# A change to a kernel

A Trainium2 kernel in raw Bass. Each change is traced through the code before it is run; then its result is given, and at the end why.

## The inputs

From the reference program:

~~~python
kernel_name = 'mk_adj_resnorm_d4_adj_r2_21c3e9'
~~~

The reference program's inputs, by name, type and shape:

~~~text
x: float32 [8192, 128]
adj: int32 [8192, 8192]
L0_gnn_a: float32 [256, 1]
L1_gnn_W_fc: float32 [128, 128]
L1_gnn_b_fc: float32 [128]
L1_gnn_w_att: float32 [256]
L1_gnn_b_att: float32 []
L2_gnn_W_w: float32 [128, 128]
L2_gnn_W_b: float32 [128]
L2_gnn_a: float32 [256, 1]
L3_gnn_W: float32 [128, 128]
L3_gnn_a: float32 [256, 1]
~~~

## The kernel

This version passes the check below. Parts that the changes do not touch are left out, as marked.

~~~python
from contextlib import ExitStack
import concourse.bass as bass
from concourse import mybir
P = 128
D = 128
TILES = 4
W = TILES * P
CHUNKS = 8
PB = 2 * CHUNKS
PCOLS = PB * P
RING = 8
QB = 4
QUADS = PB // QB
LAYERS = 4
AHEAD = 1
SLOPE = [0.01, None, 0.2, 0.2]
EPS = 1e-5
KAPPA = 8.0
CAP = 78.0
VC = D + 1
DL = D - 1
ALU = mybir.AluOpType
ACT = mybir.ActivationFunctionType
AX = mybir.AxisListType
# ... lines 25 to 27 left out
U8 = mybir.dt.uint8
U16 = mybir.dt.uint16
I32 = mybir.dt.int32
RMAX = bass.bass_isa.ReduceOp.max
class Chain:
    def __init__(self, engine, semaphore):
        self.engine, self.semaphore, self.at = engine, semaphore, 0
    def then(self, instruction):
        instruction.then_inc(self.semaphore, 1)
        self.at = self.at + 1
        self.engine.wait_ge(self.semaphore, self.at)
def gat4(nc, x, adj, a0, w1, b1, a1, w2, b2, a2, w3, a3, out):
    N = x.shape[0]
    NB = N // P
    S = NB // TILES
    PARTS = NB // PB
    NC = NB // 2
    TAIL = [6, 6, 6, 9]
    with ExitStack() as ctx:
        def sb(name, shape, dt, stack=ctx):
            return stack.enter_context(nc.sbuf_tensor(name, shape, dt))
        def sem(name):
            return ctx.enter_context(nc.semaphore(name))
        X = sb("X", [P, NB, D], F32)
        mask = sb("mask", [P, PARTS, TILES * PCOLS], U8)
        ident = sb("ident", [P, P], F32)
        ones = sb("ones", [P, P], F32)
        zeros = sb("zeros", [P, W], BF16)
        Wl = {1: sb("W1", [P, D], F32), 2: sb("W2", [P, D], F32), 3: sb("W3", [P, D], F32)}
        acol = {l: sb(f"acol{l}", [P, 2], F32) for l in (1, 2, 3)}
        arows = {l: sb(f"arows{l}", [P, 2, D], F32) for l in (1, 2, 3)}
        Wnat = {l: sb(f"Wnat{l}", [P, VC], F32) for l in (1, 2, 3)}
        bias_rows = {1: sb("bias1", [P, D], F32), 2: sb("bias2", [P, D], F32)}
        bcol = sb("bcol", [P, 1], F32)
        bdot = sb("bdot", [P, 2], F32)
        beta = sb("beta", [P, 1], F32)
        scores = sb("scores", [P, NB, 2], F32)
        tcol = sb("tcol", [P, NB], F32)
# ... lines 66 to 68 left out
        w_low = sb("w_low", [P, NB], F32)
        ones_r = sb("ones_r", [P, P], F32R)
        tpart = sb("tpart", [P, 1], F32)
        tmax = sb("tmax", [P, 1], F32)
        sbias = sb("sbias", [P, 1], F32)
        ccol = sb("ccol", [P, NB], F32)
        vcol = sb("vcol", [P, NB], F32)
        xsums = sb("xsums", [P, TILES, D], F32)
        xtot = sb("xtot", [P, 1], F32)
        xrows = sb("xrows", [P, P], F32)
        mean = sb("mean", [P, D], F32)
# ... lines 80 to 82 left out
        G = sb("G", [P, TILES, D], F32)
        Z = sb("Z", [P, TILES, D], F32)
# ... lines 85 to 91 left out
        Xnew = sb("Xnew", [P, TILES, D], F32)
        aggr = sb("aggr", [P, W], F32)
        with ExitStack() as stack:
# ... lines 95 to 98 left out
            avec = sb("avec", [P, 2, P], F32, stack)
            WT = sb("WT", [P, D], F32, stack)
            bcols = sb("bcols", [P, P], F32, stack)
            adj_in = sb("adj_in", [P, TILES, PCOLS], I32, stack)
            bytes_in = sb("bytes_in", [P, TILES, PCOLS], U8, stack)
# ... lines 104 to 114 left out
        ps = ctx.enter_context(nc.psum_tensor("ps", [P, 8, 512], F32))
        scratch = nc.dram_tensor("mask_scratch", (S, PARTS, P, TILES * PCOLS), U8, kind="Internal").ap()
        x_loaded = [sem(f"x_loaded{k}") for k in range(4)]
# ... lines 118 to 122 left out
        ident_zeroed = sem("ident_zeroed")
        ident_made = sem("ident_made")
        fills_made = sem("fills_made")
        w_turned = sem("w_turned")
        w_turn_kept = sem("w_turn_kept")
        avec_made = sem("avec_made")
        arows_summed = sem("arows_summed")
        arows_kept = sem("arows_kept")
        bias_scored = sem("bias_scored")
        wnat_made = sem("wnat_made")
        piece_positive = sem("piece_positive")
        piece_compared = sem("piece_compared")
        piece_signed = sem("piece_signed")
        piece_turned = sem("piece_turned")
        piece_kept = sem("piece_kept")
        pair_made = sem("pair_made")
# ... lines 139 to 153 left out
        x_new = sem("x_new")
        x_kept = sem("x_kept")
        scored = sem("scored")
        x_added = sem("x_added")
        tpart_made = sem("tpart_made")
        tmax_made = sem("tmax_made")
        exponents_made = sem("exponents_made")
        exps_made = sem("exps_made")
        xsums_zeroed = sem("xsums_zeroed")
        x_summed = sem("x_summed")
        xrows_made = sem("xrows_made")
        mean_summed = sem("mean_summed")
        mean_kept = sem("mean_kept")
# ... lines 167 to 170 left out
        y0_more = sem("y0_more")
# ... lines 172 to 179 left out
        w_spread = sem("w_spread")
        w_kept = sem("w_kept")
        vec_step = sem("vec_step")
        dve_waited = sem("dve_waited")
        act_waited = sem("act_waited")
        sp_waited = sem("sp_waited")
        x_v = x.rearrange("(c p b) d -> p c (b d)", p=P, b=QB)
# ... lines 187 to 192 left out
        def sums0(slot):
            return ps[:, bass.ds(2 * slot, 2), :].rearrange("p k (t e) -> p (k t) e", t=2)
        def sumsT(slot):
            return ps[:, bass.ds(slot, 1), :].rearrange("p k i -> p (k i)")
        NAT = ps[:, 2:4, :].rearrange("p k (t e) -> p (k t) e", t=2)
        X_SUM = ps[:, 3, 0:1]
        def mean_bank(l):
            return 4 if l else 0
        def mean_of(l):
            return ps[:, mean_bank(l), 0:D] if l else mean[:, :]
        HAS_S = (0, 2, 3)
# ... lines 204 to 212 left out
        def w_count(l, s):
            return s_before[l] + s
        def split_count(l, s, c):
            return ((l - 2) * S + s) * NC + c
# ... lines 217 to 220 left out
        def _(sp):
            def load_piece(s, m, t):
                g = s * PARTS + m
                if not (isinstance(g, int) and g == 0):
                    if t == TILES - 1:
                        sp.wait_ge(piece_signed, g)
                    else:
                        sp.wait_ge(piece_compared, (g - 1) * (TILES - 1) + t + 1)
                sp.dma_start(adj_in[:, t, :], adj_v[s, t, m]).then_inc(adj_loaded[t], 16)
            xq = NB // QB // 4
            for k in range(4):
# ... lines 232 to 235 left out
            def superblock0(s, last):
                for m in range(PARTS):
                    for t in range(TILES):
                        if m + 1 < PARTS:
                            load_piece(s, m + 1, t)
                        elif not last:
                            load_piece(s + 1, 0, t)
                    sp.wait_ge(piece_kept, TILES * (s * PARTS + m + 1))
                    sp.sem_inc(sp_waited, 1)
                    sp.dma_start(scratch[s, m].bitcast(I32), words[:, m, :]).then_inc(mask_saved[m], 16)
            with sp.Fori(0, S - 1) as s:
                superblock0(s, False)
            superblock0(S - 1, True)
            def load_part(l, s, m):
# ... lines 250 to 263 left out
        def _(pool):
# ... lines 265 to 270 left out
            def norm(l, s):
                pool.wait_ge(moments_made, 2 * (l * S + s + 1))
                nc.gpsimd.tensor_tensor(rstd[:, :], spread[:, :], power[:, :], ALU.pow).then_inc(rstd_made, 1)
                pool.wait_ge(rstd_made, l * S + s + 1)
                nc.gpsimd.tensor_tensor(shift[:, :], minus[:, :], rstd[:, :], ALU.mult).then_inc(norm_ready, 1)
            def low_w(n, columns):
                pool.wait_ge(w_high_made, n + 1)
                nc.gpsimd.tensor_tensor(w_low[:, columns], wcol[:, columns], w_high[:, columns].bitcast(F32),
                                        ALU.subtract).then_inc(w_low_made, 1)
            def add_x(l, s, rows):
                n = (l + 1) * S + s
                pool.wait_ge(x_added, n) if not (isinstance(n, int) and n == 0) else None
                nc.gpsimd.tensor_tensor(xsums[:, :, :], xsums[:, :, :], rows, ALU.add).then_inc(x_added, 1)
            def add_new(l, s):
                pool.wait_ge(x_new, l * S + s + 1)
                add_x(l, s, Xnew[:, :, :])
            def zero_sums(l):
                pool.wait_ge(x_summed, l + 1)
                nc.gpsimd.memset(xsums[:, :, :], 0.0).then_inc(xsums_zeroed, 1)
                pool.wait_ge(xsums_zeroed, l + 2)
            def low_weights(l, s, c):
                pool.wait_ge(high_made, split_count(l, s, c + 1))
                nc.gpsimd.tensor_tensor(split_lo[:, c % RING, :], split[:, c % RING, :],
                                        split_hi[:, c % RING, :].bitcast(F32), ALU.subtract).then_inc(low_made, 1)
# ... lines 295 to 310 left out
                        norm(l, s - 1)
                    if c == 3 * CHUNKS and not first and l < LAYERS - 1:
                        add_new(l, s - 1)
            nc.gpsimd.memset(xsums[:, :, :], 0.0).then_inc(xsums_zeroed, 1)
            pool.wait_ge(xsums_zeroed, 1)
            def add_input(q):
                pool.wait_ge(x_loaded[4 * q // S], 16)
                add_x(-1, q, X[:, TILES * q:TILES * (q + 1), :])
            for q in range(S // 2):
                add_input(q)
            for l in range(LAYERS):
                pool.wait_ge(tpart_made, l + 1)
                nc.gpsimd.partition_all_reduce(tmax[:, :], tpart[:, :], P, RMAX).then_inc(tmax_made, 1)
                if l == 0:
                    low_w(0, slice(0, TILES))
                elif l > 1:
                    low_w(S + l - 2, slice(0, NB))
                if l:
                    for q in range(S if l == 1 else AHEAD):
                        low_values(l, q)
                if l == 0:
                    for q in range(S // 2, S):
                        add_input(q)
                    for m in range(1, PARTS):
                        pool.wait_ge(exps_made, 1)
                        b = slice(PB * m, PB * (m + 1))
                        nc.gpsimd.tensor_tensor(
                            y[:, b, 0:D], X[:, b, :],
                            vcol[:, b].rearrange("p (q a) -> p q a", a=1).broadcast_to([P, PB, D]),
                            ALU.mult).then_inc(y0_more, 1)
                if l < LAYERS - 1:
                    zero_sums(l)
                if l == 0:
# ... lines 344 to 363 left out
        def _(act):
# ... lines 365 to 376 left out
                act.dma_start(bcol[:, :], b2.rearrange("(d a) -> d a", a=1)).then_inc(consts_loaded, 16)
            for l, w in ((1, w1), (2, w2), (3, w3)):
                act.dma_start(Wnat[l][:, 0:D], w[DL:D, :].broadcast_to([P, D])).then_inc(consts_loaded, 16)
            def sign_piece(s, m):
                g = s * PARTS + m
                t = TILES - 1
                act.wait_ge(adj_loaded[t], 16 * (g + 1))
                nc.scalar.activation(adj_in[:, t, :].bitcast(F32), adj_in[:, t, :], ACT.Relu)\
                    .then_inc(piece_positive, 1)
                if not (isinstance(g, int) and g == 0):
                    act.wait_ge(piece_turned, TILES * g)
                act.wait_ge(piece_positive, g + 1)
                nc.scalar.activation(bytes_in[:, t, :], adj_in[:, t, :].bitcast(F32), ACT.Sign)\
                    .then_inc(piece_signed, 1)
            def keep_piece(s, m, t):
                n = (s * PARTS + m) * TILES + t
                act.wait_ge(piece_turned, n + 1)
                if t == 0 and not (isinstance(s, int) and s == 0):
                    act.wait_ge(pair_made, ((s - 1) * PARTS + m + 1) * CHUNKS)
                    act.wait_ge(mask_saved[m], 16 * s)
                nc.scalar.activation(halves[:, m, t, :], ps[:, 4 + t, :].bitcast(U16), ACT.Copy)\
                    .then_inc(piece_kept, 1)
# ... lines 399 to 440 left out
            def between(l):
                if l:
                    act.wait_ge(x_kept, 16 * (l * S + 1))
                act.wait_ge(exponents_made, l + 1)
                if l != 1:
                    nc.scalar.activation(ccol[:, :], ccol[:, :], ACT.Exp)
                    if l:
                        nc.scalar.activation(wcol[:, :], wcol[:, :], ACT.Exp, scale=1.0 - SLOPE[l])\
                            .then_inc(w_made, 1)
                        act.wait_ge(w_made, S + l - 1)
                        nc.scalar.activation(w_high[:, :], wcol[:, :], ACT.Copy).then_inc(w_high_made, 1)
                nc.scalar.activation(vcol[:, :], vcol[:, :], ACT.Exp).then_inc(exps_made, 1)
                act.wait_ge(exps_made, l + 1)
                if l in HAS_S:
                    make_diag(l, 0)
                if l == 0:
                    nc.scalar.activation(y[:, :, D], vcol[:, :], ACT.Copy).then_inc(y0_made, 1)
                if l == 0:
                    keep_w(l, 0)
                if l == 0:
                    sign_piece(0, 0)
                    for t in range(TILES):
                        keep_piece(0, 0, t)
                if l == 0:
                    act.wait_ge(mean_summed, 1)
                    nc.scalar.activation(mean[:, :], ps[:, mean_bank(0), 0:D], ACT.Copy).then_inc(mean_kept, 1)
                    sign_piece(0, 1)
                    return
                for q in range(S if l == 1 else AHEAD):
                    high_values(l, q)
# ... lines 471 to 479 left out
            def normalise(l, s):
                act.wait_ge(norm_ready, l * S + s + 1)
                if l < LAYERS - 1:
                    act.wait_ge(scored, (l + 1) * S + s)
                    act.wait_ge(x_added, (l + 1) * S + s)
                act.wait_ge(x_kept, 16 * (l * S + s + 1))
                for t in range(TILES):
                    last = nc.scalar.activation(Xnew[:, t, :], Z[:, t, :], ACT.Identity,
# ... lines 488 to 492 left out
                else:
                    act.dma_start(out_v[s], Xnew[:, :, :].rearrange("p b d -> p (b d)"))\
                        .then_inc(x_kept, 16)
            def superblock0(s, first, last):
                for m in range(PARTS):
                    if m + 1 < PARTS or not last:
                        for t in range(TILES):
                            keep_piece(s if m + 1 < PARTS else s + 1, (m + 1) % PARTS, t)
                    if m + 2 < PARTS or not last:
                        sign_piece(s if m + 2 < PARTS else s + 1, (m + 2) % PARTS)
                    if m == 1 and not last:
                        make_diag(0, s + 1)
                    if m == 2 and not last:
                        keep_w(0, s + 1)
                    if m == 1 and not first:
                        normalise(0, s - 1)
# ... lines 509 to 551 left out
        def _(pe):
            pe.sem_inc(pair_free, RING)
            def turn_piece(s, m, t):
                g = s * PARTS + m
                if t == TILES - 1:
                    pe.wait_ge(piece_signed, g + 1)
                else:
                    pe.wait_ge(piece_compared, g * (TILES - 1) + t + 1)
                if not (isinstance(g, int) and g == 0):
                    pe.wait_ge(piece_kept, (g - 1) * TILES + t + 1)
                for c in range(QUADS):
                    last = pe.transpose(ps[:, 4 + t, c * P:(c + 1) * P],
                                        bytes32[:, t, c * P:(c + 1) * P], ident[:, :])
                last.then_inc(piece_turned, 1)
            pe.wait_ge(ident_made, 1)
            def make_constants():
                pe.wait_ge(consts_loaded, 16 * 12)
                for l in (1, 2, 3):
                    if l > 1:
                        pe.wait_ge(w_turn_kept, l - 1)
                    pe.transpose(ps[:, 2, 0:P], Wl[l][:, :], ident[:, :]).then_inc(w_turned, 1)
                    pe.wait_ge(w_turn_kept, l)
                    pe.wait_ge(avec_made, 2 * l)
                    if l > 1:
                        pe.wait_ge(arows_kept, l - 1)
                    for h in range(2):
                        pe.matmul(ps[:, 1, h * D:(h + 1) * D], avec[:, h, :], WT[:, :], start=True, stop=True)\
                            .then_inc(arows_summed, 1)
                pe.wait_ge(fills_made, 3)
                pe.matmul(ps[:, 0, 0:2], bcols[:, :], acol[2][:, :], start=True, stop=True).then_inc(bias_scored, 1)
                pe.wait_ge(arows_kept, 3)
            def spread_w(l, s):
                n = w_count(l, s)
                pe.wait_ge(diag_made, n + 1)
                if l == 0 and not (isinstance(n, int) and n == 0):
                    pe.wait_ge(w_kept, n)
                if isinstance(n, int) and n == 0:
                    pe.wait_ge(ones_cast, 1)
                for part in range(2):
                    last = pe.matmul(w_sums(l, s), ones_r[:, :],
                                     w_diag[:, part, :, :].rearrange("p t i -> p (t i)"),
                                     start=part == 0, stop=part == 1)
                last.then_inc(w_spread, 1)
            def between(l):
                if l == 0:
                    spread_w(0, 0)
                    for t in range(TILES - 1):
                        turn_piece(0, 0, t)
                    pe.wait_ge(w_kept, 1)
                    make_constants()
                    turn_piece(0, 0, TILES - 1)
                pe.wait_ge(x_added, (l + 1) * S)
                for t in range(TILES):
                    last = pe.matmul(X_SUM, xsums[:, t, :], ones[:, 0:1], start=t == 0, stop=t == TILES - 1)
                last.then_inc(x_summed, 1)
                pe.wait_ge(xrows_made, l + 1)
                if l == 1:
                    pe.wait_ge(piece_kept, TILES * PARTS * S)
                of_mean = pe.matmul(ps[:, mean_bank(l), 0:D], xrows[:, :], Wl[l][:, :] if l else ident[:, :],
                                    start=True, stop=l not in bias_rows)
                if l in bias_rows:
                    of_mean = pe.matmul(ps[:, mean_bank(l), 0:D], ident[:, :], bias_rows[l][:, :],
                                        start=False, stop=True)
                of_mean.then_inc(mean_summed, 1)
                if l > 1:
                    spread_w(l, 0)
                if l == 0:
                    pe.wait_ge(y0_made, 2)
                    pe.wait_ge(mean_kept, 1)
            def superblock0(s, slot, first, last):
                if not (isinstance(s, int) and s < 2):
                    pe.wait_ge(scored, S + s - 1)
                for k in range(2):
                    pe.matmul(sums0(slot)[:, 2 * k:2 * k + 2, 0:VC], zeros[:, 0:P], zeros[:, 0:2 * VC],
                              start=True, stop=False, skip_group_check=True)
                for m in range(PARTS):
                    end = m == PARTS - 1
                    if first and m:
                        pe.wait_ge(y0_more, m)
                    for c in range(CHUNKS):
                        pe.wait_ge(pair_made, s * NC + CHUNKS * m + c + 1)
                        for b in range(2):
                            for t in range(TILES):
                                mm = pe.matmul(sums0(slot)[:, t, 0:VC], pair[:, c % RING, b, t * P:(t + 1) * P],
                                               y[:, PB * m + 2 * c + b, :], start=False,
                                               stop=end and c == CHUNKS - 1 and b == 1, skip_group_check=True)
                        mm.then_inc(pair_free, 1)
                        if m == 3 and c == 0 and not last:
                            pe.wait_ge(w_kept, s + 2)
                        if c < TILES and (not end or not last):
                            turn_piece(s if not end else s + 1, (m + 1) % PARTS, c)
                        if m == 2 and c == CHUNKS - 1 and not last:
                            pe.wait_ge(piece_kept, TILES * (s * PARTS + 3) + 1)
                            spread_w(0, s + 1)
            def natural_sums(l, s):
                pe.wait_ge(aggr_kept, (l - 1) * S + s + 1)
                if not (isinstance(s, int) and s == 0 and l == 1):
                    pe.wait_ge(sums_read, l * S + s)
# ... lines 650 to 704 left out
        def _(dve):
            chain = Chain(dve, vec_step)
            nc.vector.memset(ones[:, :], 1.0).then_inc(fills_made, 1)
            nc.vector.memset(zeros[:, :], 0.0).then_inc(fills_made, 1)
            dve.wait_ge(fills_made, 1)
            nc.vector.tensor_copy(ones_r[:, :], ones[:, :]).then_inc(ones_cast, 1)
            def compare_piece(s, m, t):
                g = s * PARTS + m
                dve.wait_ge(adj_loaded[t], 16 * (g + 1))
                if not (isinstance(g, int) and g == 0):
                    dve.wait_ge(piece_turned, (g - 1) * TILES + t + 1)
                nc.vector.tensor_scalar(bytes_in[:, t, :], adj_in[:, t, :], 0.0, None, ALU.is_gt)\
                    .then_inc(piece_compared, 1)
            def score_rows(l, s, t, rows, which=None):
                if t == 0 and not (isinstance(s, int) and s == 0 and l == 0):
                    dve.wait_ge(scored, l * S + s)
# ... lines 721 to 739 left out
                                            tmax[:, 0:1], CAP / (1.0 - SLOPE[0]), ALU.add, ALU.min)\
                        .then_inc(w_asked, 1)
            def make_constants():
                dve.wait_ge(consts_loaded, 16 * 12)
                dve.wait_ge(fills_made, 2)
                nc.vector.tensor_scalar(bcols[:, :], ones[:, :], bcol[:, 0:1], None, ALU.mult).then_inc(fills_made, 1)
                nc.vector.memset(beta[:, :], 0.0).then_inc(fills_made, 1)
                for l in (1, 2, 3):
                    dve.wait_ge(w_turned, l)
                    if l > 1:
                        dve.wait_ge(arows_summed, 2 * (l - 1))
                    nc.vector.tensor_copy(WT[:, :], ps[:, 2, 0:P]).then_inc(w_turn_kept, 1)
                    for h in range(2):
                        nc.vector.tensor_scalar(avec[:, h, :], ones[:, :], acol[l][:, h:h + 1], None, ALU.mult)\
                            .then_inc(avec_made, 1)
                    dve.wait_ge(arows_summed, 2 * l)
                    nc.vector.tensor_copy(arows[l][:, :, :].rearrange("p h k -> p (h k)"), ps[:, 1, 0:2 * D])\
                        .then_inc(arows_kept, 1)
                dve.wait_ge(bias_scored, 1)
                dve.wait_ge(fills_made, 4)
                chain.then(nc.vector.tensor_copy(bdot[:, :], ps[:, 0, 0:2]))
                dve.wait_ge(ident_made, 1)
                for l in (1, 2, 3):
                    chain.then(nc.vector.tensor_tensor(Wnat[l][:, 0:D], Wl[l][:, :], Wnat[l][:, 0:D], ALU.subtract))
                    nc.vector.tensor_copy(Wnat[l][:, D:VC], ident[:, DL:D]).then_inc(wnat_made, 1)
                for l in bias_rows:
                    nc.vector.scalar_tensor_tensor(Wnat[l][:, 0:D], bias_rows[l][:, :], ident[:, DL:D],
                                                   Wnat[l][:, 0:D], ALU.mult, ALU.add).then_inc(wnat_made, 1)
                dve.wait_ge(wnat_made, 5)
                chain.then(nc.vector.tensor_tensor(beta[:, :], bdot[:, 0:1], bdot[:, 1:2], ALU.add))
            def between(l):
                dve.wait_ge(scored, (l + 1) * S)
                nc.vector.tensor_reduce(tpart[:, :], scores[:, :, 1], AX.X, ALU.max).then_inc(tpart_made, 1)
                dve.wait_ge(tmax_made, l + 1)
                chain.then(nc.vector.tensor_scalar(tcol[:, :], scores[:, :, 1], tmax[:, 0:1], None, ALU.subtract))
                if l != 1:
                    chain.then(nc.vector.tensor_scalar(ccol[:, :], tcol[:, :], -(1.0 - SLOPE[l]), CAP,
                                                       ALU.mult, ALU.min))
                    if l == 2:
                        chain.then(nc.vector.tensor_tensor(sbias[:, :], tmax[:, :], beta[:, :], ALU.add))
                    if l:
                        guard = sbias if l == 2 else tmax
                        chain.then(nc.vector.tensor_scalar(wcol[:, :], scores[:, :, 0], guard[:, 0:1],
                                                           CAP / (1.0 - SLOPE[l]), ALU.add, ALU.min))
                nc.vector.tensor_scalar(vcol[:, :], tcol[:, :], KAPPA, None, ALU.subtract)\
                    .then_inc(exponents_made, 1)
                if l == 0:
                    for t in range(TILES):
                        score_s(0, t)
                    dve.wait_ge(exps_made, 1)
                    nc.vector.tensor_tensor(y[:, 0:PB, 0:D], X[:, 0:PB, :],
                                            vcol[:, 0:PB].rearrange("p (q a) -> p q a", a=1).broadcast_to([P, PB, D]),
                                            ALU.mult).then_inc(y0_made, 1)
                    for t in range(TILES - 1):
                        compare_piece(0, 0, t)
                    make_constants()
                dve.wait_ge(x_summed, l + 1)
                chain.then(nc.vector.tensor_copy(xtot[:, :], X_SUM))
                if l:
                    dve.wait_ge(mean_summed, l)
                nc.vector.tensor_scalar(xrows[:, :], ones[:, :], xtot[:, 0:1], 1.0 / N, ALU.mult, ALU.mult)\
                    .then_inc(xrows_made, 1)
                dve.wait_ge(exps_made, l + 1)
                if l > 1:
                    v = vcol[:, :].rearrange("p (c b) -> p c b", b=2)
                    nc.vector.tensor_copy(y_full[:, :, DL], v[:, :, 0])
                    nc.vector.tensor_tensor(y_full[:, :, 0:DL],
                                            X[:, :, :].rearrange("p (c b) d -> p c b d", b=2)[:, :, 0, 0:DL],
                                            v[:, :, 0:1].broadcast_to([P, NC, DL]), ALU.mult)\
                        .then_inc(y_full_made, 1)
# ... lines 810 to 884 left out
            def superblock(l, s, slot, first, last, base):
                for m in range(PARTS):
# ... lines 887 to 891 left out
                    if behind:
                        stages = tail(l, s - 1, 1 - slot, base + (s - 1) * TAIL[l])
                    dve.wait_ge(*loaded)
                    for c in range(CHUNKS):
                        if l == 0 and c < TILES - 1 and (m + 1 < PARTS or not last):
                            compare_piece(s if m + 1 < PARTS else s + 1, (m + 1) % PARTS, c)
                        step(l, s, slot, m, c, c % RING)
                        if l == 0 and m == 0 and c < TILES and not last:
                            score_s(s + 1, c)
                        if behind:
                            next(stages, None)
# ... lines 903 to 921 left out
_INS = ["x", "adj", "L0_gnn_a", "L1_gnn_W_fc", "L1_gnn_b_fc", "L1_gnn_w_att", "L2_gnn_W_w", "L2_gnn_W_b",
        "L2_gnn_a", "L3_gnn_W", "L3_gnn_a"]
def kernel(**inputs):
# ... lines 925 to 930 left out
    for name in _INS:
# ... lines 932 to 935 left out
        args.append(nc.dram_tensor(f"in_{name}_dram", a.shape, _mybir.dt.from_np(a.dtype), kind="ExternalInput").ap())
    n, d = inputs["x"].shape
    args.append(nc.dram_tensor("out_0_dram", (n, d), _mybir.dt.float32, kind="ExternalOutput").ap())
# ... lines 939 to 942 left out
~~~

## The check

Each version is built for the chip and then run in the instruction-level simulator with its race detector on. The run must end, and the outputs must be finite and agree with the reference within bounds. A version can fail by a data race, a semaphore race, a deadlock, NaN or inf, wrong values, a read of memory that it has not written, or a refusal by the build. The simulator fills memory that was never written with NaN and refuses most reads of bytes that still belong to an earlier tile.

## Change 1, to the kernel above

~~~diff
--- before.py
+++ after.py
@@ -13,6 +13,9 @@
 QUADS = PB // QB
 LAYERS = 4
 AHEAD = 1
+COMPARED = 2
+SQUASHED = TILES - COMPARED
+STEEP = 100.0
 SLOPE = [0.01, None, 0.2, 0.2]
 EPS = 1e-5
 KAPPA = 8.0
@@ -28,7 +31,6 @@
 U8 = mybir.dt.uint8
 U16 = mybir.dt.uint16
 I32 = mybir.dt.int32
-RMAX = bass.bass_isa.ReduceOp.max
 class Chain:
     def __init__(self, engine, semaphore):
         self.engine, self.semaphore, self.at = engine, semaphore, 0
@@ -59,6 +61,7 @@
         Wnat = {l: sb(f"Wnat{l}", [P, VC], F32) for l in (1, 2, 3)}
         bias_rows = {1: sb("bias1", [P, D], F32), 2: sb("bias2", [P, D], F32)}
         bcol = sb("bcol", [P, 1], F32)
+        half = sb("half", [P, 1], F32)
         bdot = sb("bdot", [P, 2], F32)
         beta = sb("beta", [P, 1], F32)
         scores = sb("scores", [P, NB, 2], F32)
@@ -69,6 +72,7 @@
         w_low = sb("w_low", [P, NB], F32)
         ones_r = sb("ones_r", [P, P], F32R)
         tpart = sb("tpart", [P, 1], F32)
+        tdiag = sb("tdiag", [P, P], F32)
         tmax = sb("tmax", [P, 1], F32)
         sbias = sb("sbias", [P, 1], F32)
         ccol = sb("ccol", [P, NB], F32)
@@ -123,6 +127,7 @@
         ident_zeroed = sem("ident_zeroed")
         ident_made = sem("ident_made")
         fills_made = sem("fills_made")
+        half_made = sem("half_made")
         w_turned = sem("w_turned")
         w_turn_kept = sem("w_turn_kept")
         avec_made = sem("avec_made")
@@ -130,9 +135,9 @@
         arows_kept = sem("arows_kept")
         bias_scored = sem("bias_scored")
         wnat_made = sem("wnat_made")
-        piece_positive = sem("piece_positive")
         piece_compared = sem("piece_compared")
-        piece_signed = sem("piece_signed")
+        piece_first = sem("piece_first")
+        piece_squashed = sem("piece_squashed")
         piece_turned = sem("piece_turned")
         piece_kept = sem("piece_kept")
         pair_made = sem("pair_made")
@@ -155,8 +160,8 @@
         x_kept = sem("x_kept")
         scored = sem("scored")
         x_added = sem("x_added")
-        tpart_made = sem("tpart_made")
-        tmax_made = sem("tmax_made")
+        tdiag_made = sem("tdiag_made")
+        tparts_spread = sem("tparts_spread")
         exponents_made = sem("exponents_made")
         exps_made = sem("exps_made")
         xsums_zeroed = sem("xsums_zeroed")
@@ -180,6 +185,8 @@
         w_spread = sem("w_spread")
         w_kept = sem("w_kept")
         vec_step = sem("vec_step")
+        const_step = sem("const_step")
+        bias_kept = sem("bias_kept")
         dve_waited = sem("dve_waited")
         act_waited = sem("act_waited")
         sp_waited = sem("sp_waited")
@@ -196,8 +203,11 @@
             return ps[:, bass.ds(slot, 1), :].rearrange("p k i -> p (k i)")
         NAT = ps[:, 2:4, :].rearrange("p k (t e) -> p (k t) e", t=2)
         X_SUM = ps[:, 3, 0:1]
+        T_SPREAD = ps[:, 5, 2 * P:3 * P]
         def mean_bank(l):
-            return 4 if l else 0
+            return 4 if l else 3
+        def mean_sums(l):
+            return ps[:, mean_bank(l), 0:D] if l else ps[:, mean_bank(0), P:P + D]
         def mean_of(l):
             return ps[:, mean_bank(l), 0:D] if l else mean[:, :]
         HAS_S = (0, 2, 3)
@@ -222,10 +232,13 @@
             def load_piece(s, m, t):
                 g = s * PARTS + m
                 if not (isinstance(g, int) and g == 0):
-                    if t == TILES - 1:
-                        sp.wait_ge(piece_signed, g)
+                    if t >= COMPARED:
+                        if isinstance(g, int) and g == 1:
+                            sp.wait_ge(piece_first, t - COMPARED + 1)
+                        else:
+                            sp.wait_ge(piece_squashed, (g - 2) * SQUASHED + t - COMPARED + 1)
                     else:
-                        sp.wait_ge(piece_compared, (g - 1) * (TILES - 1) + t + 1)
+                        sp.wait_ge(piece_compared, (g - 1) * COMPARED + t + 1)
                 sp.dma_start(adj_in[:, t, :], adj_v[s, t, m]).then_inc(adj_loaded[t], 16)
             xq = NB // QB // 4
             for k in range(4):
@@ -243,7 +256,8 @@
                     sp.wait_ge(piece_kept, TILES * (s * PARTS + m + 1))
                     sp.sem_inc(sp_waited, 1)
                     sp.dma_start(scratch[s, m].bitcast(I32), words[:, m, :]).then_inc(mask_saved[m], 16)
-            with sp.Fori(0, S - 1) as s:
+            superblock0(0, False)
+            with sp.Fori(1, S - 1) as s:
                 superblock0(s, False)
             superblock0(S - 1, True)
             def load_part(l, s, m):
@@ -277,17 +291,16 @@
                 pool.wait_ge(w_high_made, n + 1)
                 nc.gpsimd.tensor_tensor(w_low[:, columns], wcol[:, columns], w_high[:, columns].bitcast(F32),
                                         ALU.subtract).then_inc(w_low_made, 1)
-            def add_x(l, s, rows):
-                n = (l + 1) * S + s
-                pool.wait_ge(x_added, n) if not (isinstance(n, int) and n == 0) else None
-                nc.gpsimd.tensor_tensor(xsums[:, :, :], xsums[:, :, :], rows, ALU.add).then_inc(x_added, 1)
             def add_new(l, s):
-                pool.wait_ge(x_new, l * S + s + 1)
-                add_x(l, s, Xnew[:, :, :])
+                n = l * S + s
+                pool.wait_ge(x_new, n + 1)
+                if not (isinstance(n, int) and n == 0):
+                    pool.wait_ge(x_added, n)
+                nc.gpsimd.tensor_tensor(xsums[:, :, :], xsums[:, :, :], Xnew[:, :, :], ALU.add).then_inc(x_added, 1)
             def zero_sums(l):
                 pool.wait_ge(x_summed, l + 1)
                 nc.gpsimd.memset(xsums[:, :, :], 0.0).then_inc(xsums_zeroed, 1)
-                pool.wait_ge(xsums_zeroed, l + 2)
+                pool.wait_ge(xsums_zeroed, l + 1)
             def low_weights(l, s, c):
                 pool.wait_ge(high_made, split_count(l, s, c + 1))
                 nc.gpsimd.tensor_tensor(split_lo[:, c % RING, :], split[:, c % RING, :],
@@ -311,16 +324,7 @@
                         norm(l, s - 1)
                     if c == 3 * CHUNKS and not first and l < LAYERS - 1:
                         add_new(l, s - 1)
-            nc.gpsimd.memset(xsums[:, :, :], 0.0).then_inc(xsums_zeroed, 1)
-            pool.wait_ge(xsums_zeroed, 1)
-            def add_input(q):
-                pool.wait_ge(x_loaded[4 * q // S], 16)
-                add_x(-1, q, X[:, TILES * q:TILES * (q + 1), :])
-            for q in range(S // 2):
-                add_input(q)
             for l in range(LAYERS):
-                pool.wait_ge(tpart_made, l + 1)
-                nc.gpsimd.partition_all_reduce(tmax[:, :], tpart[:, :], P, RMAX).then_inc(tmax_made, 1)
                 if l == 0:
                     low_w(0, slice(0, TILES))
                 elif l > 1:
@@ -328,16 +332,6 @@
                 if l:
                     for q in range(S if l == 1 else AHEAD):
                         low_values(l, q)
-                if l == 0:
-                    for q in range(S // 2, S):
-                        add_input(q)
-                    for m in range(1, PARTS):
-                        pool.wait_ge(exps_made, 1)
-                        b = slice(PB * m, PB * (m + 1))
-                        nc.gpsimd.tensor_tensor(
-                            y[:, b, 0:D], X[:, b, :],
-                            vcol[:, b].rearrange("p (q a) -> p q a", a=1).broadcast_to([P, PB, D]),
-                            ALU.mult).then_inc(y0_more, 1)
                 if l < LAYERS - 1:
                     zero_sums(l)
                 if l == 0:
@@ -377,17 +371,13 @@
                 act.dma_start(bcol[:, :], b2.rearrange("(d a) -> d a", a=1)).then_inc(consts_loaded, 16)
             for l, w in ((1, w1), (2, w2), (3, w3)):
                 act.dma_start(Wnat[l][:, 0:D], w[DL:D, :].broadcast_to([P, D])).then_inc(consts_loaded, 16)
-            def sign_piece(s, m):
+            def squash_piece(s, m, t):
                 g = s * PARTS + m
-                t = TILES - 1
                 act.wait_ge(adj_loaded[t], 16 * (g + 1))
-                nc.scalar.activation(adj_in[:, t, :].bitcast(F32), adj_in[:, t, :], ACT.Relu)\
-                    .then_inc(piece_positive, 1)
                 if not (isinstance(g, int) and g == 0):
-                    act.wait_ge(piece_turned, TILES * g)
-                act.wait_ge(piece_positive, g + 1)
-                nc.scalar.activation(bytes_in[:, t, :], adj_in[:, t, :].bitcast(F32), ACT.Sign)\
-                    .then_inc(piece_signed, 1)
+                    act.wait_ge(piece_turned, TILES * (g - 1) + t + 1)
+                nc.scalar.activation(bytes_in[:, t, :], adj_in[:, t, :], ACT.Sigmoid, bias=half[:, :], scale=STEEP)\
+                    .then_inc(piece_squashed, 1)
             def keep_piece(s, m, t):
                 n = (s * PARTS + m) * TILES + t
                 act.wait_ge(piece_turned, n + 1)
@@ -458,13 +448,14 @@
                 if l == 0:
                     keep_w(l, 0)
                 if l == 0:
-                    sign_piece(0, 0)
+                    act.wait_ge(half_made, 1)
                     for t in range(TILES):
                         keep_piece(0, 0, t)
                 if l == 0:
                     act.wait_ge(mean_summed, 1)
-                    nc.scalar.activation(mean[:, :], ps[:, mean_bank(0), 0:D], ACT.Copy).then_inc(mean_kept, 1)
-                    sign_piece(0, 1)
+                    nc.scalar.activation(mean[:, :], mean_sums(0), ACT.Copy).then_inc(mean_kept, 1)
+                    for t in range(COMPARED, TILES):
+                        squash_piece(0, 1, t)
                     return
                 for q in range(S if l == 1 else AHEAD):
                     high_values(l, q)
@@ -481,7 +472,8 @@
                 act.wait_ge(norm_ready, l * S + s + 1)
                 if l < LAYERS - 1:
                     act.wait_ge(scored, (l + 1) * S + s)
-                    act.wait_ge(x_added, (l + 1) * S + s)
+                    if not (isinstance(s, int) and l * S + s == 0):
+                        act.wait_ge(x_added, l * S + s)
                 act.wait_ge(x_kept, 16 * (l * S + s + 1))
                 for t in range(TILES):
                     last = nc.scalar.activation(Xnew[:, t, :], Z[:, t, :], ACT.Identity,
@@ -493,13 +485,20 @@
                 else:
                     act.dma_start(out_v[s], Xnew[:, :, :].rearrange("p b d -> p (b d)"))\
                         .then_inc(x_kept, 16)
+            def values0(m):
+                for k in range(PB * m, PB * (m + 1)):
+                    done = nc.scalar.activation(y[:, k, 0:D], X[:, k, :], ACT.Identity, scale=vcol[:, k:k + 1])
+                done.then_inc(y0_more, 1)
             def superblock0(s, first, last):
                 for m in range(PARTS):
+                    if first and m + 1 < PARTS:
+                        values0(m + 1)
                     if m + 1 < PARTS or not last:
                         for t in range(TILES):
                             keep_piece(s if m + 1 < PARTS else s + 1, (m + 1) % PARTS, t)
                     if m + 2 < PARTS or not last:
-                        sign_piece(s if m + 2 < PARTS else s + 1, (m + 2) % PARTS)
+                        for t in range(COMPARED, TILES):
+                            squash_piece(s if m + 2 < PARTS else s + 1, (m + 2) % PARTS, t)
                     if m == 1 and not last:
                         make_diag(0, s + 1)
                     if m == 2 and not last:
@@ -553,10 +552,12 @@
             pe.sem_inc(pair_free, RING)
             def turn_piece(s, m, t):
                 g = s * PARTS + m
-                if t == TILES - 1:
-                    pe.wait_ge(piece_signed, g + 1)
+                if t >= COMPARED and isinstance(g, int) and g == 0:
+                    pe.wait_ge(piece_first, t - COMPARED + 1)
+                elif t >= COMPARED:
+                    pe.wait_ge(piece_squashed, (g - 1) * SQUASHED + t - COMPARED + 1)
                 else:
-                    pe.wait_ge(piece_compared, g * (TILES - 1) + t + 1)
+                    pe.wait_ge(piece_compared, g * COMPARED + t + 1)
                 if not (isinstance(g, int) and g == 0):
                     pe.wait_ge(piece_kept, (g - 1) * TILES + t + 1)
                 for c in range(QUADS):
@@ -566,20 +567,26 @@
             pe.wait_ge(ident_made, 1)
             def make_constants():
                 pe.wait_ge(consts_loaded, 16 * 12)
+                pe.wait_ge(mean_kept, 1)
                 for l in (1, 2, 3):
-                    if l > 1:
-                        pe.wait_ge(w_turn_kept, l - 1)
                     pe.transpose(ps[:, 2, 0:P], Wl[l][:, :], ident[:, :]).then_inc(w_turned, 1)
+                    yield
                     pe.wait_ge(w_turn_kept, l)
                     pe.wait_ge(avec_made, 2 * l)
                     if l > 1:
                         pe.wait_ge(arows_kept, l - 1)
                     for h in range(2):
-                        pe.matmul(ps[:, 1, h * D:(h + 1) * D], avec[:, h, :], WT[:, :], start=True, stop=True)\
-                            .then_inc(arows_summed, 1)
+                        pe.matmul(ps[:, 3, P + h * D:P + (h + 1) * D], avec[:, h, :], WT[:, :],
+                                  start=True, stop=True).then_inc(arows_summed, 1)
                 pe.wait_ge(fills_made, 3)
-                pe.matmul(ps[:, 0, 0:2], bcols[:, :], acol[2][:, :], start=True, stop=True).then_inc(bias_scored, 1)
-                pe.wait_ge(arows_kept, 3)
+                pe.matmul(ps[:, 2, 0:2], bcols[:, :], acol[2][:, :], start=True, stop=True)\
+                    .then_inc(bias_scored, 1)
+            def sum_input(k):
+                pe.wait_ge(x_loaded[k], 16)
+                for b in range(PB * k, PB * (k + 1)):
+                    last = pe.matmul(X_SUM, X[:, b, :], ones[:, 0:1], start=b == 0, stop=b == NB - 1)
+                if k == PARTS - 1:
+                    last.then_inc(x_summed, 1)
             def spread_w(l, s):
                 n = w_count(l, s)
                 pe.wait_ge(diag_made, n + 1)
@@ -592,38 +599,47 @@
                                      w_diag[:, part, :, :].rearrange("p t i -> p (t i)"),
                                      start=part == 0, stop=part == 1)
                 last.then_inc(w_spread, 1)
+            def spread_tparts(l):
+                pe.wait_ge(tdiag_made, l + 1)
+                pe.matmul(T_SPREAD, ones[:, :], tdiag[:, :], start=True, stop=True).then_inc(tparts_spread, 1)
             def between(l):
                 if l == 0:
+                    pe.wait_ge(fills_made, 2)
+                    sum_input(0)
+                    sum_input(1)
+                    spread_tparts(0)
+                    sum_input(2)
                     spread_w(0, 0)
-                    for t in range(TILES - 1):
+                    sum_input(3)
+                    for t in range(TILES):
                         turn_piece(0, 0, t)
-                    pe.wait_ge(w_kept, 1)
-                    make_constants()
-                    turn_piece(0, 0, TILES - 1)
-                pe.wait_ge(x_added, (l + 1) * S)
-                for t in range(TILES):
-                    last = pe.matmul(X_SUM, xsums[:, t, :], ones[:, 0:1], start=t == 0, stop=t == TILES - 1)
-                last.then_inc(x_summed, 1)
+                else:
+                    if l == 1:
+                        pe.wait_ge(piece_kept, TILES * PARTS * S)
+                    spread_tparts(l)
+                    pe.wait_ge(x_added, l * S)
+                    for t in range(TILES):
+                        last = pe.matmul(X_SUM, xsums[:, t, :], ones[:, 0:1], start=t == 0, stop=t == TILES - 1)
+                    last.then_inc(x_summed, 1)
                 pe.wait_ge(xrows_made, l + 1)
-                if l == 1:
-                    pe.wait_ge(piece_kept, TILES * PARTS * S)
-                of_mean = pe.matmul(ps[:, mean_bank(l), 0:D], xrows[:, :], Wl[l][:, :] if l else ident[:, :],
+                of_mean = pe.matmul(mean_sums(l), xrows[:, :], Wl[l][:, :] if l else ident[:, :],
                                     start=True, stop=l not in bias_rows)
                 if l in bias_rows:
-                    of_mean = pe.matmul(ps[:, mean_bank(l), 0:D], ident[:, :], bias_rows[l][:, :],
+                    of_mean = pe.matmul(mean_sums(l), ident[:, :], bias_rows[l][:, :],
                                         start=False, stop=True)
                 of_mean.then_inc(mean_summed, 1)
                 if l > 1:
                     spread_w(l, 0)
                 if l == 0:
                     pe.wait_ge(y0_made, 2)
-                    pe.wait_ge(mean_kept, 1)
+                    pe.wait_ge(w_kept, 1)
             def superblock0(s, slot, first, last):
                 if not (isinstance(s, int) and s < 2):
                     pe.wait_ge(scored, S + s - 1)
                 for k in range(2):
                     pe.matmul(sums0(slot)[:, 2 * k:2 * k + 2, 0:VC], zeros[:, 0:P], zeros[:, 0:2 * VC],
                               start=True, stop=False, skip_group_check=True)
+                constants = make_constants() if first else None
                 for m in range(PARTS):
                     end = m == PARTS - 1
                     if first and m:
@@ -636,6 +652,8 @@
                                                y[:, PB * m + 2 * c + b, :], start=False,
                                                stop=end and c == CHUNKS - 1 and b == 1, skip_group_check=True)
                         mm.then_inc(pair_free, 1)
+                        if first and CHUNKS * m + c in (4, 10, 16, 22):
+                            next(constants, None)
                         if m == 3 and c == 0 and not last:
                             pe.wait_ge(w_kept, s + 2)
                         if c < TILES and (not end or not last):
@@ -643,6 +661,9 @@
                         if m == 2 and c == CHUNKS - 1 and not last:
                             pe.wait_ge(piece_kept, TILES * (s * PARTS + 3) + 1)
                             spread_w(0, s + 1)
+                if first:
+                    pe.wait_ge(arows_kept, 3)
+                    pe.wait_ge(bias_kept, 1)
             def natural_sums(l, s):
                 pe.wait_ge(aggr_kept, (l - 1) * S + s + 1)
                 if not (isinstance(s, int) and s == 0 and l == 1):
@@ -706,6 +727,7 @@
             chain = Chain(dve, vec_step)
             nc.vector.memset(ones[:, :], 1.0).then_inc(fills_made, 1)
             nc.vector.memset(zeros[:, :], 0.0).then_inc(fills_made, 1)
+            nc.vector.memset(half[:, :], -0.5 * STEEP).then_inc(half_made, 1)
             dve.wait_ge(fills_made, 1)
             nc.vector.tensor_copy(ones_r[:, :], ones[:, :]).then_inc(ones_cast, 1)
             def compare_piece(s, m, t):
@@ -714,7 +736,7 @@
                 if not (isinstance(g, int) and g == 0):
                     dve.wait_ge(piece_turned, (g - 1) * TILES + t + 1)
                 nc.vector.tensor_scalar(bytes_in[:, t, :], adj_in[:, t, :], 0.0, None, ALU.is_gt)\
-                    .then_inc(piece_compared, 1)
+                    .then_inc(piece_compared if t < COMPARED else piece_first, 1)
             def score_rows(l, s, t, rows, which=None):
                 if t == 0 and not (isinstance(s, int) and s == 0 and l == 0):
                     dve.wait_ge(scored, l * S + s)
@@ -740,10 +762,15 @@
                                             tmax[:, 0:1], CAP / (1.0 - SLOPE[0]), ALU.add, ALU.min)\
                         .then_inc(w_asked, 1)
             def make_constants():
+                step = Chain(dve, const_step)
                 dve.wait_ge(consts_loaded, 16 * 12)
-                dve.wait_ge(fills_made, 2)
                 nc.vector.tensor_scalar(bcols[:, :], ones[:, :], bcol[:, 0:1], None, ALU.mult).then_inc(fills_made, 1)
-                nc.vector.memset(beta[:, :], 0.0).then_inc(fills_made, 1)
+                for l in (1, 2, 3):
+                    step.then(nc.vector.tensor_tensor(Wnat[l][:, 0:D], Wl[l][:, :], Wnat[l][:, 0:D], ALU.subtract))
+                    nc.vector.tensor_copy(Wnat[l][:, D:VC], ident[:, DL:D]).then_inc(wnat_made, 1)
+                for l in bias_rows:
+                    nc.vector.scalar_tensor_tensor(Wnat[l][:, 0:D], bias_rows[l][:, :], ident[:, DL:D],
+                                                   Wnat[l][:, 0:D], ALU.mult, ALU.add).then_inc(wnat_made, 1)
                 for l in (1, 2, 3):
                     dve.wait_ge(w_turned, l)
                     if l > 1:
@@ -752,25 +779,23 @@
                     for h in range(2):
                         nc.vector.tensor_scalar(avec[:, h, :], ones[:, :], acol[l][:, h:h + 1], None, ALU.mult)\
                             .then_inc(avec_made, 1)
+                    yield
                     dve.wait_ge(arows_summed, 2 * l)
-                    nc.vector.tensor_copy(arows[l][:, :, :].rearrange("p h k -> p (h k)"), ps[:, 1, 0:2 * D])\
+                    nc.vector.tensor_copy(arows[l][:, :, :].rearrange("p h k -> p (h k)"), ps[:, 3, P:3 * P])\
                         .then_inc(arows_kept, 1)
                 dve.wait_ge(bias_scored, 1)
-                dve.wait_ge(fills_made, 4)
-                chain.then(nc.vector.tensor_copy(bdot[:, :], ps[:, 0, 0:2]))
-                dve.wait_ge(ident_made, 1)
-                for l in (1, 2, 3):
-                    chain.then(nc.vector.tensor_tensor(Wnat[l][:, 0:D], Wl[l][:, :], Wnat[l][:, 0:D], ALU.subtract))
-                    nc.vector.tensor_copy(Wnat[l][:, D:VC], ident[:, DL:D]).then_inc(wnat_made, 1)
-                for l in bias_rows:
-                    nc.vector.scalar_tensor_tensor(Wnat[l][:, 0:D], bias_rows[l][:, :], ident[:, DL:D],
-                                                   Wnat[l][:, 0:D], ALU.mult, ALU.add).then_inc(wnat_made, 1)
+                nc.vector.tensor_copy(bdot[:, :], ps[:, 2, 0:2]).then_inc(bias_kept, 1)
+                dve.wait_ge(bias_kept, 1)
                 dve.wait_ge(wnat_made, 5)
-                chain.then(nc.vector.tensor_tensor(beta[:, :], bdot[:, 0:1], bdot[:, 1:2], ALU.add))
+                step.then(nc.vector.tensor_tensor(beta[:, :], bdot[:, 0:1], bdot[:, 1:2], ALU.add))
             def between(l):
                 dve.wait_ge(scored, (l + 1) * S)
-                nc.vector.tensor_reduce(tpart[:, :], scores[:, :, 1], AX.X, ALU.max).then_inc(tpart_made, 1)
-                dve.wait_ge(tmax_made, l + 1)
+                chain.then(nc.vector.tensor_reduce(tpart[:, :], scores[:, :, 1], AX.X, ALU.max))
+                dve.wait_ge(ident_made, 1)
+                nc.vector.tensor_scalar(tdiag[:, :], ident[:, :], tpart[:, 0:1], None, ALU.mult)\
+                    .then_inc(tdiag_made, 1)
+                dve.wait_ge(tparts_spread, l + 1)
+                chain.then(nc.vector.tensor_reduce(tmax[:, :], T_SPREAD, AX.X, ALU.max))
                 chain.then(nc.vector.tensor_scalar(tcol[:, :], scores[:, :, 1], tmax[:, 0:1], None, ALU.subtract))
                 if l != 1:
                     chain.then(nc.vector.tensor_scalar(ccol[:, :], tcol[:, :], -(1.0 - SLOPE[l]), CAP,
@@ -790,9 +815,8 @@
                     nc.vector.tensor_tensor(y[:, 0:PB, 0:D], X[:, 0:PB, :],
                                             vcol[:, 0:PB].rearrange("p (q a) -> p q a", a=1).broadcast_to([P, PB, D]),
                                             ALU.mult).then_inc(y0_made, 1)
-                    for t in range(TILES - 1):
+                    for t in range(TILES):
                         compare_piece(0, 0, t)
-                    make_constants()
                 dve.wait_ge(x_summed, l + 1)
                 chain.then(nc.vector.tensor_copy(xtot[:, :], X_SUM))
                 if l:
@@ -892,10 +916,14 @@
                     if behind:
                         stages = tail(l, s - 1, 1 - slot, base + (s - 1) * TAIL[l])
                     dve.wait_ge(*loaded)
+                    if l == 0 and first and m == 0:
+                        constants = make_constants()
                     for c in range(CHUNKS):
-                        if l == 0 and c < TILES - 1 and (m + 1 < PARTS or not last):
+                        if l == 0 and c < COMPARED and (m + 1 < PARTS or not last):
                             compare_piece(s if m + 1 < PARTS else s + 1, (m + 1) % PARTS, c)
                         step(l, s, slot, m, c, c % RING)
+                        if l == 0 and first and CHUNKS * m + c in (8, 14, 20, 26):
+                            next(constants, None)
                         if l == 0 and m == 0 and c < TILES and not last:
                             score_s(s + 1, c)
                         if behind:
~~~

### Trace

1. Hunks in order.
 - Constants `COMPARED = 2`, `SQUASHED = 2`, `STEEP`; `RMAX` goes.
 - New tiles `half` [P,1] and `tdiag` [P,P].
 - Semaphores: `half_made`, `piece_first`, `piece_squashed`, `tdiag_made`, `tparts_spread`, `const_step`, `bias_kept` come; `piece_positive`, `piece_signed`, `tpart_made`, `tmax_made` go.
 - `T_SPREAD` in bank 5, columns 256:384; the layer-0 mean moves from bank 0 to bank 3, columns 128:256.
 - SP: load waits recounted, superblock 0 peeled.
 - Pool: the input sums, the max and the `y` products go; `x_added` and `xsums_zeroed` are recounted.
 - ACT: Relu and Sign become one Sigmoid on tiles 2 and 3; `values0` is new.
 - PE: `make_constants` becomes a generator on banks 2 and 3; `sum_input` and `spread_tparts` are new; `w_kept` wait moves.
 - DVE: `half` memset, four first compares, generator constants, max through PE.

2. Does the Sigmoid give the same mask? The operand is `100*adj - 50`. Zero gives about 2e-22, stored in U8 as 0; one gives fp32 1.0, stored as 1; any larger or negative integer saturates the same way. The bias is a [P,1] F32 pointer and the scale an immediate, which the ScalarE page allows. `half` is filled by DVE with `half_made`, and ACT has `act.wait_ge(half_made, 1)` before its first squash. Values hold.

3. Piece counts. Piece g=0: DVE compares t=0,1 into `piece_compared` (1,2) and t=2,3 into `piece_first` (1,2). PE's g=0 waits are 1,2 on each. For g=1, DVE brings compared to 3,4; PE asks `1*2+t+1` = 3,4. ACT brings squashed to 1,2; PE asks `(1-1)*2+t-2+1` = 1,2. For g=5 PE asks 9,10 squashed; pieces 1..5 give ten. The last, g=63, asks 126, from 63 pieces of two. SP loading g=1 waits `piece_first` 1,2; loading g=2 waits squashed 1,2, which is piece 1. In the loop from s=1, g is at least 5, so the integer special case is needed only in the peeled call. These agree.

4. Can `bytes_in` be overwritten before PE reads it? Squash of (g,t) waits `piece_turned` at `4*(g-1)+t+1`; the turns increment in order t=0..3. For g=1, t=2 that is 3, the turn of piece 0 tile 2. No.

5. ACT and PE around the first pieces. PE: sums, `spread_w(0,0)`, four turns, mean, then superblock 0. ACT: Exp, diagonal, `keep_w`, four keeps, mean copy, squashes of piece 1. DVE: the `y` product after `exps_made`, four compares, `xtot`, `xrows`. PE's four turns need only compares; ACT's keeps need those turns; the mean needs `xrows_made`, which DVE reaches after `x_summed`. PE's turn of piece 1 tile 2 at c=2 needs ACT past the mean, whose matmul precedes it. No cycle.

6. Input sum. With NB=64 (four parts of 16), `sum_input(k)` takes blocks 16k..16k+15 after `x_loaded[k]`. Start is at b=0, stop at b=63, all in bank 3 column 0. Matmuls between go to bank 5 and to `w_sums(0,0)`. Would the latter clear bank 3's bits? The body of `w_sums` is left out. The old code wrote it before turns into banks 4, 5, 6 without a `w_kept` wait, but put that wait before constants in banks 0, 1, 2, a mean in bank 0, `X_SUM` in bank 3 and the turn into bank 7. The new code moves the mean out of bank 0 and holds `w_kept` before superblock 0 zeroes banks 0 and 1, which fits bank 0 or 1. Nothing printed shows a clash, but the bank itself is not shown.

7. Max through PE. `tdiag` is ident times `tpart`; `ones.T @ tdiag` puts tpart[j] in column j of every partition, and a free-axis max gives `tmax`. `chain.then` guards `tpart` and `tmax`; `tdiag` is rewritten only after DVE has waited `tparts_spread`. Bank 5 is next written by `turn_piece(0,0,1)`, which waits `piece_compared` 2, issued by DVE after the waited reduce. At l=1 PE first has `pe.wait_ge(piece_kept, TILES * PARTS * S)`, so every piece is out of bank 5.

8. Bank 3 in layer 0: X_SUM, DVE's copy, `xrows_made`, mean matmul, ACT's copy, `mean_kept`, then `pe.wait_ge(mean_kept, 1)` at the head of the generator before bank 3 gets arows. A start there clears bits, not data, per the Trainium skill's PSUM page, and X_SUM has already been read.

9. Generators. PE resumes at 4, 10, 16, 22; DVE at 8, 14, 20, 26. Three yields make four resumes on each.
 - PE 4: transpose 1. DVE 8: WT and avec for 1.
 - PE 10: needs `w_turn_kept` 1 and `avec_made` 2; arows matmuls, transpose 2. DVE 14: keeps arows 1, makes WT 2.
 - PE 16 needs `arows_kept` 1 and `w_turn_kept` 2, both from DVE 14. DVE 20 needs PE 16.
 - PE 22 needs DVE 20: `arows_kept` 2, `avec_made` 6, `fills_made` 3. DVE 26 needs `bias_scored` from PE 22.

 DVE may run at most RING=8 pairs ahead: step 26 needs pair 18 freed, and PE reaches 22 unblocked. No deadlock.

10. Do these banks meet the sums? Superblock 0 at slot 0 uses banks 0 and 1; constants use 2 and 3. Slot 1 begins after `pe.wait_ge(arows_kept, 3)` and `pe.wait_ge(bias_kept, 1)`. Bank 2's bias matmul follows `w_turn_kept` 3. WT is rewritten after `arows_summed` 2(l-1). Later DVE reads of arows[1] in layer 0 come after sums from PE, which waited `arows_kept` 1 and 2 before them. The chain `const_step` leaves `vec_step` counts for `base` alone. `beta` lost its memset, but the final add writes the whole [P,1] tile.

11. `values0`. ACT writes y for parts 1..3, each block scaled by its vcol column. vcol is ACT's own Exp, followed by `act.wait_ge(exps_made, l + 1)`; X was loaded before the scores behind `exponents_made`. PE waits `y0_more` m, and ACT issues `values0(m+1)` before the keeps at m. Column D is written separately and counted in `y0_made`. X is rewritten only after sums that consumed these products.

12. Pool counts. `xsums` is zeroed once x_summed is l+1, giving `xsums_zeroed` l+1. `add_new(0,0)` is first; n=1 waits for 1. PE's between(1) asks `x_added` S=16, the adds of layer 0; between(3) asks 48. `normalise` asks l*S+s, matching adds already done. The removed `tpart_made` wait also ordered `low_values`; that wait is implied by ACT's values after `exponents_made`, though `low_values` is left out. Pool's `low_w(0)` precedes `zero_sums(0)`, so PE's `spread_w(0,0)` is not blocked by `x_summed`.

13. Space grows by 516 bytes per partition before any padding; the total cannot be formed.

14. Weighing: the riskiest new access is the reuse of banks 2 and 3 for constants within superblock 0, closed by `mean_kept` at the start and `arows_kept`/`bias_kept` at the end. The unseen remainder is the bank of `w_sums(0,0)`, where a data race or wrong sum would arise if it were bank 3 or 7. The printed lines show no fault, so the forecast is a pass.

Verdict before the run: it passes the check (chance of passing: 77 in 100).

### Result

The version passed the check. It also gave the right result on a Trainium2 chip.

## Why change 1 passed

A near version failed with a data race:

~~~text
PsumBankConflict: PSUM bank conflict (core 0): DVE READ(ps) and the earlier PE WRITE(ps) both use PSUM bank 2, partitions 0-31, and nothing orders them: the earlier instruction is PE instruction #202 and engine DVE is only synchronized with PE instructions through #201.
Prior Instruction I-3227 :  PE Matmult out=[dt.float32@ps_set+1024:[[4096, 128], [1, 128]]] in=[dt.float32@ident_set:[[128, 128], [1, 128]], dt.float32@W2_set:[[128, 128], [1, 128]]] start_tensor_calc=True stop_tensor_calc=True is_transpose=True tile_size=(128, 128) tile_position=(0, 0)  update:S[w_turned]++1
[cut]
~~~

From that version to this one:

~~~diff
--- before.py
+++ after.py
@@ -568,4 +568,5 @@
             def make_constants():
                 pe.wait_ge(consts_loaded, 16 * 12)
+                pe.wait_ge(mean_kept, 1)
                 for l in (1, 2, 3):
                     pe.transpose(ps[:, 2, 0:P], Wl[l][:, :], ident[:, :]).then_inc(w_turned, 1)
@@ -576,8 +577,8 @@
                         pe.wait_ge(arows_kept, l - 1)
                     for h in range(2):
-                        pe.matmul(ps[:, 2, P + h * D:P + (h + 1) * D], avec[:, h, :], WT[:, :],
+                        pe.matmul(ps[:, 3, P + h * D:P + (h + 1) * D], avec[:, h, :], WT[:, :],
                                   start=True, stop=True).then_inc(arows_summed, 1)
                 pe.wait_ge(fills_made, 3)
-                pe.matmul(ps[:, 2, 3 * P:3 * P + 2], bcols[:, :], acol[2][:, :], start=True, stop=True)\
+                pe.matmul(ps[:, 2, 0:2], bcols[:, :], acol[2][:, :], start=True, stop=True)\
                     .then_inc(bias_scored, 1)
             def sum_input(k):
@@ -662,5 +663,4 @@
                             spread_w(0, s + 1)
                 if first:
-                    pe.wait_ge(mean_kept, 1)
                     pe.wait_ge(arows_kept, 3)
                     pe.wait_ge(bias_kept, 1)
@@ -782,8 +782,8 @@
                     yield
                     dve.wait_ge(arows_summed, 2 * l)
-                    nc.vector.tensor_copy(arows[l][:, :, :].rearrange("p h k -> p (h k)"), ps[:, 2, P:3 * P])\
+                    nc.vector.tensor_copy(arows[l][:, :, :].rearrange("p h k -> p (h k)"), ps[:, 3, P:3 * P])\
                         .then_inc(arows_kept, 1)
                 dve.wait_ge(bias_scored, 1)
-                nc.vector.tensor_copy(bdot[:, :], ps[:, 2, 3 * P:3 * P + 2]).then_inc(bias_kept, 1)
+                nc.vector.tensor_copy(bdot[:, :], ps[:, 2, 0:2]).then_inc(bias_kept, 1)
                 dve.wait_ge(bias_kept, 1)
                 dve.wait_ge(wnat_made, 5)
~~~

The easiest place to break was the split of `make_constants` into two generators. After `arows_summed` reaches `2 * l`, PE runs on into the next transpose while DVE copies `arows[l]` out of PSUM. Nothing orders that transpose against the copy: PE's `arows_kept` wait comes after the transpose and its `yield`.

The two may overlap because they use different banks. The transpose writes `ps[:, 2, 0:P]`, and the copy reads `ps[:, 3, P:3 * P]`. The near version read `ps[:, 2, P:3 * P]`. Its message names PE's transpose of `W2_set` into bank 2 as #202, with DVE synchronized through #201, likely the second arows matmul of l=1. The DVE read is not named; likely it is the copy of `arows[1]`. The columns differ, but the message rejects the shared bank, as does the PSUM page's guard by bank × quadrant.

Using bank 3 comes with `pe.wait_ge(mean_kept, 1)` at the generator's head, so that ACT has copied the mean first. The next arows matmuls wait for `arows_kept`, and the bias matmul reuses bank 2 after `w_turn_kept` 3. The old kernel had transpose and arows in banks 2 and 1.

By the PSUM page the near version's overlap could raise `PSUM_COLLISION` on a chip; not run. This version passed there too.

The trace in hindsight. The forecast was right, but the trace missed the deciding pair. Steps 9 and 10 traced the resumes and banks without testing DVE's read of `arows[l]` against PE's transpose of l+1. Step 14 credits "`mean_kept` at the start and `arows_kept`/`bias_kept` at the end"; what keeps that pair apart is banks 2 and 3.

Step 9 is false in "PE 22 needs DVE 20: `arows_kept` 2, `avec_made` 6, `fills_made` 3": the third `fills_made` comes from the `bcols` product at DVE's resume at 8. The order still holds.

Step 6 guessed at the left-out `w_sums`; the pass shows no clash there, but does not print its bank. Steps 10, 11 and 12 lean on `tail`, `score_rows` and `low_values`, which are left out in whole or in part.

To carry over. When a serial PE and DVE sequence is split so that PE issues its next PSUM write before DVE has read the last result, check each unordered write and read pair by bank and partitions, not by columns.
